# Order of the late attention and routing stages against the expert matmuls on TensorE, with the matching ScalarE step

A Trainium2 kernel in raw Bass, reviewed for correctness before it was run.

## The reference

~~~python
import numpy as np
import jax
import jax.numpy as jnp
def _softmax(x, axis=-1):
    return jax.nn.softmax(x, axis=axis)
def _gelu(x):
    return jax.nn.gelu(x, approximate=True)
def _silu(x):
    return jax.nn.silu(x)
def _sigmoid(x):
    return jax.nn.sigmoid(x)
def _layernorm(x, axis=-1, eps=1e-05):
    m = jnp.mean(x, axis=axis, keepdims=True)
    v = jnp.var(x, axis=axis, keepdims=True)
    return (x - m) / jnp.sqrt(v + eps)
def _scatter_add(tgt, idx, src, axis=0):
    return tgt.at[idx].add(src)
def _segment_sum(src, seg, n):
    return jax.ops.segment_sum(src, seg, n)
kernel_name = 'mk_adaln_d2_jaxref_r8_079e14'
def setup_inputs(seed: int=0):
    np.random.seed(seed)
    _w = jnp.asarray
    def _L0_attn_setup():
        import jax, jax.numpy as jnp
        import numpy as np
        LN_EPS = 1e-05
        key = jax.random.key(seed)
        ks = jax.random.split(key, 7)
        B, L, D, N = (8, 256, 128, 16)
        x = jax.random.normal(ks[0], (B, L, D), jnp.float32)
        A = jax.random.normal(ks[1], (D, N, N), jnp.float32) * (0.2 / np.sqrt(N))
        Bp = jax.random.normal(ks[2], (D, N), jnp.float32)
        Cp = jax.random.normal(ks[3], (D, N), jnp.float32)
        Dp = jax.random.normal(ks[4], (D,), jnp.float32)
        Wg = jax.random.normal(ks[5], (D, D), jnp.float32) / np.sqrt(D)
        bg = jnp.zeros((D,), jnp.float32)
        gamma = jnp.ones((D,), jnp.float32)
        beta = jnp.zeros((D,), jnp.float32)
        return dict(x=x, A=A, Bp=Bp, Cp=Cp, Dp=Dp, Wg=Wg, bg=bg, gamma=gamma, beta=beta)
    _L0_attn_in = _L0_attn_setup()
    def _L0_ffn_setup():
        import jax, jax.numpy as jnp
        import numpy as np
        NUM_EXPERTS = 8
        D_MODEL = 128
        D_OUT = 128
        key = jax.random.key(seed)
        ks = jax.random.split(key, 5)
        B, S = (2, 256)
        x = jax.random.normal(ks[0], (B, S, D_MODEL), dtype=jnp.float32)
        gate_w = jax.random.normal(ks[1], (D_MODEL, NUM_EXPERTS), dtype=jnp.float32) * 0.02
        gate_b = jnp.zeros((NUM_EXPERTS,), dtype=jnp.float32)
        expert_w = jax.random.normal(ks[2], (NUM_EXPERTS, D_MODEL, D_OUT), dtype=jnp.float32) * 0.02
        expert_b = jnp.zeros((NUM_EXPERTS, D_OUT), dtype=jnp.float32)
        return {'x': x, 'gate_w': gate_w, 'gate_b': gate_b, 'expert_w': expert_w, 'expert_b': expert_b}
    _L0_ffn_in = _L0_ffn_setup()
    _L0_c = _w((lambda *s: np.random.randn(*s).astype(np.float32) * 0.05)(16, 128))
    _L0_wmod = _w((lambda *s: np.random.randn(*s).astype(np.float32) * 0.05)(128, 6 * 128) * 128 ** (-0.5))
    def _L1_attn_setup():
        import jax, jax.numpy as jnp
        import numpy as np
        D_MODEL = 128
        N_HEADS = 16
        D_HEAD = D_MODEL // N_HEADS
        key = jax.random.key(seed)
        ks = jax.random.split(key, 5)
        B, S = (1, 256)
        x = jax.random.normal(ks[0], (B, S, D_MODEL), dtype=jnp.float32)
        lim = float(np.sqrt(6.0 / (2 * D_MODEL)))
        def w(k):
            return jax.random.uniform(k, (D_MODEL, D_MODEL), jnp.float32, -lim, lim)
        return {'x': x, 'Wq': w(ks[1]), 'bq': jnp.zeros((D_MODEL,), jnp.float32), 'Wk': w(ks[2]), 'bk': jnp.zeros((D_MODEL,), jnp.float32), 'Wv': w(ks[3]), 'bv': jnp.zeros((D_MODEL,), jnp.float32), 'Wo': w(ks[4]), 'bo': jnp.zeros((D_MODEL,), jnp.float32)}
    _L1_attn_in = _L1_attn_setup()
    def _L1_ffn_setup():
        import jax, jax.numpy as jnp
        import numpy as np
        B, S, D = (1, 256, 128)
        I = 256
        E = 8
        K = 2
        LIMIT = 7.0
        ALPHA = 1.702
        EPS = 1e-05
        def _swiglu(h):
            x_glu = jnp.minimum(h[..., ::2], LIMIT)
            x_lin = jnp.clip(h[..., 1::2], -LIMIT, LIMIT)
            return x_glu * jax.nn.sigmoid(ALPHA * x_glu) * (x_lin + 1.0)
        def _moe(t, gate_w, gate_b, mlp1_w, mlp1_b, mlp2_w, mlp2_b):
            T = t.shape[0]
            logits = t @ gate_w + gate_b
            top_v, top_i = jax.lax.top_k(logits, K)
            probs = jax.nn.softmax(top_v, axis=-1)
            w = jnp.zeros((T, E), t.dtype).at[jnp.arange(T)[:, None], top_i].set(probs)
            def body(acc, ew):
                w1, b1, w2, b2, we = ew
                h = _swiglu(t @ w1 + b1)
                y = h @ w2 + b2
                return (acc + we[:, None] * y, None)
            acc0 = jnp.zeros((T, t.shape[1]), t.dtype)
            acc, _ = jax.lax.scan(body, acc0, (mlp1_w, mlp1_b, mlp2_w, mlp2_b, w.T))
            return acc
        key = jax.random.key(seed)
        ks = jax.random.split(key, 4)
        s = 0.02
        return {'x': jax.random.normal(ks[0], (B, S, D), jnp.float32), 'norm_scale': jnp.ones((D,), jnp.float32), 'gate_w': jax.random.normal(ks[1], (D, E), jnp.float32) * s, 'gate_b': jnp.zeros((E,), jnp.float32), 'mlp1_w': jax.random.normal(ks[2], (E, D, 2 * I), jnp.float32) * s, 'mlp1_b': jnp.zeros((E, 2 * I), jnp.float32), 'mlp2_w': jax.random.normal(ks[3], (E, I, D), jnp.float32) * s, 'mlp2_b': jnp.zeros((E, D), jnp.float32)}
    _L1_ffn_in = _L1_ffn_setup()
    _L1_c = _w((lambda *s: np.random.randn(*s).astype(np.float32) * 0.05)(16, 128))
    _L1_wmod = _w((lambda *s: np.random.randn(*s).astype(np.float32) * 0.05)(128, 6 * 128) * 128 ** (-0.5))
    _d = {'L0_attn_x': _L0_attn_in['x'], 'L0_attn_A': _L0_attn_in['A'], 'L0_attn_Bp': _L0_attn_in['Bp'], 'L0_attn_Cp': _L0_attn_in['Cp'], 'L0_attn_Dp': _L0_attn_in['Dp'], 'L0_attn_Wg': _L0_attn_in['Wg'], 'L0_attn_bg': _L0_attn_in['bg'], 'L0_attn_gamma': _L0_attn_in['gamma'], 'L0_attn_beta': _L0_attn_in['beta'], 'L0_ffn_gate_w': _L0_ffn_in['gate_w'], 'L0_ffn_gate_b': _L0_ffn_in['gate_b'], 'L0_ffn_expert_w': _L0_ffn_in['expert_w'], 'L0_ffn_expert_b': _L0_ffn_in['expert_b'], 'L0_c': _L0_c, 'L0_wmod': _L0_wmod, 'L1_attn_Wq': _L1_attn_in['Wq'], 'L1_attn_bq': _L1_attn_in['bq'], 'L1_attn_Wk': _L1_attn_in['Wk'], 'L1_attn_bk': _L1_attn_in['bk'], 'L1_attn_Wv': _L1_attn_in['Wv'], 'L1_attn_bv': _L1_attn_in['bv'], 'L1_attn_Wo': _L1_attn_in['Wo'], 'L1_attn_bo': _L1_attn_in['bo'], 'L1_ffn_norm_scale': _L1_ffn_in['norm_scale'], 'L1_ffn_gate_w': _L1_ffn_in['gate_w'], 'L1_ffn_gate_b': _L1_ffn_in['gate_b'], 'L1_ffn_mlp1_w': _L1_ffn_in['mlp1_w'], 'L1_ffn_mlp1_b': _L1_ffn_in['mlp1_b'], 'L1_ffn_mlp2_w': _L1_ffn_in['mlp2_w'], 'L1_ffn_mlp2_b': _L1_ffn_in['mlp2_b'], 'L1_c': _L1_c, 'L1_wmod': _L1_wmod}
    _x0 = _d['L0_attn_x']
    _d['L0_attn_x'] = jax.random.normal(jax.random.fold_in(jax.random.key(seed), 1), (16, 512, 128), dtype=_x0.dtype)
    del _x0
    return _d
def reference(L0_attn_x, L0_attn_A, L0_attn_Bp, L0_attn_Cp, L0_attn_Dp, L0_attn_Wg, L0_attn_bg, L0_attn_gamma, L0_attn_beta, L0_ffn_gate_w, L0_ffn_gate_b, L0_ffn_expert_w, L0_ffn_expert_b, L0_c, L0_wmod, L1_attn_Wq, L1_attn_bq, L1_attn_Wk, L1_attn_bk, L1_attn_Wv, L1_attn_bv, L1_attn_Wo, L1_attn_bo, L1_ffn_norm_scale, L1_ffn_gate_w, L1_ffn_gate_b, L1_ffn_mlp1_w, L1_ffn_mlp1_b, L1_ffn_mlp2_w, L1_ffn_mlp2_b, L1_c, L1_wmod):
    def _L0_attn_ref(x, A, Bp, Cp, Dp, Wg, bg, gamma, beta):
        import jax, jax.numpy as jnp
        import numpy as np
        LN_EPS = 1e-05
        gate = jax.nn.sigmoid(jnp.einsum('bld,ed->ble', x, Wg) + bg)
        xg = x * gate
        Bsz, L, D = xg.shape
        N = A.shape[-1]
        def step(s, xt):
            s = jnp.einsum('bdn,dnm->bdm', s, A) + xt[..., None] * Bp
            y = jnp.einsum('bdn,dn->bd', s, Cp) + Dp * xt
            return (s, y)
        s0 = jnp.zeros((Bsz, D, N), xg.dtype)
        _, ys = jax.lax.scan(step, s0, jnp.moveaxis(xg, 1, 0))
        y = jnp.moveaxis(ys, 0, 1) + xg
        mu = jnp.mean(y, axis=-1, keepdims=True)
        var = jnp.var(y, axis=-1, keepdims=True)
        return (y - mu) * jax.lax.rsqrt(var + LN_EPS) * gamma + beta
    def _L0_ffn_ref(x, gate_w, gate_b, expert_w, expert_b):
        import jax, jax.numpy as jnp
        import numpy as np
        NUM_EXPERTS = 8
        D_MODEL = 128
        D_OUT = 128
        orig_shape = x.shape
        xt = x.reshape(-1, D_MODEL)
        logits = xt @ gate_w + gate_b
        gates = jax.nn.softmax(logits, axis=-1)
        sel = jnp.argmax(gates, axis=-1)
        onehot = jax.nn.one_hot(sel, NUM_EXPERTS, dtype=xt.dtype)
        y_all = jnp.einsum('td,edh->eth', xt, expert_w) + expert_b[:, None, :]
        out = jnp.einsum('te,eth->th', onehot, y_all)
        return out.reshape(*orig_shape[:-1], D_OUT)
    def _L1_attn_ref(x, Wq, bq, Wk, bk, Wv, bv, Wo, bo):
        import jax, jax.numpy as jnp
        import numpy as np
        D_MODEL = 128
        N_HEADS = 16
        D_HEAD = D_MODEL // N_HEADS
        B, S, _ = x.shape
        H, d = (N_HEADS, D_HEAD)
        q = x @ Wq.T + bq
        k = x @ Wk.T + bk
        v = x @ Wv.T + bv
        def to_z(t):
            return t.reshape(B, S, H, d).transpose(0, 2, 1, 3).reshape(B * H, S, d)
        q = jax.nn.softplus(to_z(q))
        k = jax.nn.softplus(to_z(k))
        v = to_z(v)
        kv = jnp.cumsum(k[:, :, :, None] * v[:, :, None, :], axis=1)
        k1 = jnp.cumsum(k, axis=1)
        num = jnp.einsum('zsD,zsDe->zse', q, kv)
        den = jnp.sum(q * k1, axis=-1, keepdims=True)
        out = num / den
        out = out.reshape(B, H, S, d).transpose(0, 2, 1, 3).reshape(B, S, H * d)
        return out @ Wo.T + bo
    def _L1_ffn_ref(x, norm_scale, gate_w, gate_b, mlp1_w, mlp1_b, mlp2_w, mlp2_b):
        import jax, jax.numpy as jnp
        import numpy as np
        B, S, D = (1, 256, 128)
        I = 256
        E = 8
        K = 2
        LIMIT = 7.0
        ALPHA = 1.702
        EPS = 1e-05
        def _swiglu(h):
            x_glu = jnp.minimum(h[..., ::2], LIMIT)
            x_lin = jnp.clip(h[..., 1::2], -LIMIT, LIMIT)
            return x_glu * jax.nn.sigmoid(ALPHA * x_glu) * (x_lin + 1.0)
        def _moe(t, gate_w, gate_b, mlp1_w, mlp1_b, mlp2_w, mlp2_b):
            T = t.shape[0]
            logits = t @ gate_w + gate_b
            top_v, top_i = jax.lax.top_k(logits, K)
            probs = jax.nn.softmax(top_v, axis=-1)
            w = jnp.zeros((T, E), t.dtype).at[jnp.arange(T)[:, None], top_i].set(probs)
            def body(acc, ew):
                w1, b1, w2, b2, we = ew
                h = _swiglu(t @ w1 + b1)
                y = h @ w2 + b2
                return (acc + we[:, None] * y, None)
            acc0 = jnp.zeros((T, t.shape[1]), t.dtype)
            acc, _ = jax.lax.scan(body, acc0, (mlp1_w, mlp1_b, mlp2_w, mlp2_b, w.T))
            return acc
        Bx, Sx, Dx = x.shape
        ms = jnp.mean(x * x, axis=-1, keepdims=True)
        t = (x * jax.lax.rsqrt(ms + EPS) * norm_scale).reshape(Bx * Sx, Dx)
        y = _moe(t, gate_w, gate_b, mlp1_w, mlp1_b, mlp2_w, mlp2_b)
        return x + y.reshape(Bx, Sx, Dx)
    x = L0_attn_x
    mod = (_silu(L0_c) @ L0_wmod).reshape(L0_c.shape[0], 6, 1, -1)
    sa, ca, ga, sb, cb, gb = (mod[:, 0], mod[:, 1], mod[:, 2], mod[:, 3], mod[:, 4], mod[:, 5])
    ga = (2 * (ga >= 0) - 1) * jnp.maximum(jnp.abs(ga), 0.25)
    gb = (2 * (gb >= 0) - 1) * jnp.maximum(jnp.abs(gb), 0.25)
    h = _layernorm(x, axis=-1) * (1 + ca) + sa
    x = x + ga * _L0_attn_ref(h, L0_attn_A, L0_attn_Bp, L0_attn_Cp, L0_attn_Dp, L0_attn_Wg, L0_attn_bg, L0_attn_gamma, L0_attn_beta)
    h = _layernorm(x, axis=-1) * (1 + cb) + sb
    x = x + gb * _L0_ffn_ref(h, L0_ffn_gate_w, L0_ffn_gate_b, L0_ffn_expert_w, L0_ffn_expert_b)
    mod = (_silu(L1_c) @ L1_wmod).reshape(L1_c.shape[0], 6, 1, -1)
    sa, ca, ga, sb, cb, gb = (mod[:, 0], mod[:, 1], mod[:, 2], mod[:, 3], mod[:, 4], mod[:, 5])
    ga = (2 * (ga >= 0) - 1) * jnp.maximum(jnp.abs(ga), 0.25)
    gb = (2 * (gb >= 0) - 1) * jnp.maximum(jnp.abs(gb), 0.25)
    h = _layernorm(x, axis=-1) * (1 + ca) + sa
    x = x + ga * _L1_attn_ref(h, L1_attn_Wq, L1_attn_bq, L1_attn_Wk, L1_attn_bk, L1_attn_Wv, L1_attn_bv, L1_attn_Wo, L1_attn_bo)
    h = _layernorm(x, axis=-1) * (1 + cb) + sb
    x = x + gb * _L1_ffn_ref(h, L1_ffn_norm_scale, L1_ffn_gate_w, L1_ffn_gate_b, L1_ffn_mlp1_w, L1_ffn_mlp1_b, L1_ffn_mlp2_w, L1_ffn_mlp2_b)
    return x
_drawn_inputs = setup_inputs
def setup_inputs(seed=0):
    import zlib
    import numpy as np
    out = dict(_drawn_inputs(seed))
    spreads = {'L0_attn_bg': (0.0, 0.762),
     'L0_attn_gamma': (1.0, 0.2),
     'L0_attn_beta': (0.0, 0.334),
     'L0_ffn_gate_b': (0.0, 0.1),
     'L0_ffn_expert_b': (0.0, 0.34),
     'L1_attn_bq': (0.0, 2.0),
     'L1_attn_bk': (0.0, 2.0),
     'L1_attn_bv': (0.0, 0.317),
     'L1_attn_bo': (0.0, 0.356),
     'L1_ffn_norm_scale': (1.0, 0.6),
     'L1_ffn_gate_b': (0.0, 0.8),
     'L1_ffn_mlp1_b': (0.0, 0.8),
     'L1_ffn_mlp2_b': (0.0, 0.515)}
    factors = {'L1_attn_Wq': 8.0,
     'L1_attn_Wk': 6.232,
     'L1_ffn_gate_w': 3.849,
     'L1_ffn_mlp1_w': 8.0,
     'L1_ffn_mlp2_w': 7.757}
    for name, (base, spread) in spreads.items():
        noise = np.random.default_rng([zlib.crc32(name.encode()), seed]).standard_normal(out[name].shape)
        drawn = base * np.exp(spread * noise) if base else spread * noise
        out[name] = jnp.asarray(drawn.astype(out[name].dtype))
    for name, factor in factors.items():
        out[name] = (out[name] * factor).astype(out[name].dtype)
    return out
~~~

## The kernel before

This version passed the check below.

Parts that the change does not touch are left out, as marked.

~~~python
from contextlib import ExitStack
import concourse.bass as bass
from concourse import mybir
from concourse.alu_op_type import AluOpType as ALU
F32 = mybir.dt.float32
BF16 = mybir.dt.bfloat16
I32 = mybir.dt.int32
U32 = mybir.dt.uint32
ACT = mybir.ActivationFunctionType
AX = mybir.AxisListType
P = 128
D = 128
C = 4
N = 16
R = 8
G = D // R
H = 16
HD = D // H
E = 8
I2 = 512
U = 4
EPS = 1e-5
LEVELS = 7
NOWHERE = 1e6
CON = {}
for _name, _width in (("ident", P), ("upto", P), ("before", P), ("ones", P), ("group_of", R), ("head_of", H), ("iota", E), ("powers", E), ("token", 16), ("restart", 128), ("minus_half", 16)):
    CON[_name] = (sum(w for _, w in CON.values()), _width)
CON_W = sum(w for _, w in CON.values())
ROWS = ("ga_gamma", "ga_beta", "cb1", "sb1", "gb1")
def build(nc, a, out):
    B = a["x"].shape[0]
    NI = B // U
    TILES = B * C
    rows_dram = nc.dram_tensor("rows_dram", [B, len(ROWS) * D], F32).ap()
    taps_dram = nc.dram_tensor("taps_dram", [D, 2 * P], F32)
    ctx = ExitStack()
    names_used = []
    with ctx:
        def sb(name, shape, dt=F32, scope=ctx):
            names_used.append(name)
            return scope.enter_context(nc.sbuf_tensor(f"{name}_{len(names_used)}", shape, dt))
        phase_sems = []
        passed = nc.alloc_semaphore(name="passed")
        def sem(name):
            phase_sems.append(nc.alloc_semaphore(name=name))
# ... lines 46 to 56 left out
        ps = ctx.enter_context(nc.psum_tensor("ps", [P, 8, 512], F32))
# ... lines 58 to 70 left out
        TO_STATE, CARRY, TO_OUT = range(3)
# ... lines 72 to 74 left out
        with ExitStack() as sc:
            QR = 4
            Q = QR * N
            HALVES = P // Q
            FOURS = 4
            GQ = G // FOURS
            TQ = P // FOURS
            NB = 8
            SLOTS = FOURS * LEVELS
# ... lines 84 to 155 left out
            EARLY = 3
# ... lines 157 to 161 left out
            with nc.Block() as block:
# ... lines 163 to 403 left out
                def _(pe):
# ... lines 405 to 416 left out
                    for lv in range(LEVELS):
# ... lines 418 to 420 left out
                        for q in range(FOURS):
                            slot = FOURS * lv + q
                            if lv:
                                pe.wait_ge(s_sqc, slot - FOURS + 1)
                                pe.wait_ge(s_sqtc, slot - FOURS + 1)
                            if lv == 2 and q == FOURS - 1:
                                pe.wait_ge(s_modv, 2)
                            for which, (left, right) in enumerate(((power_t, power), (power, power_t))):
                                for n in range(GQ):
                                    g = GQ * q + n
                                    for j in range(HALVES):
                                        width = m + Q if lv < LEVELS - 1 or which == j == 0 else m
                                        if which and j and lv == LEVELS - 1:
                                            nc.tensor.matmul(ps[of_half(j), 2 * q + 1, n * P + m:n * P + m + Q], power_t[of_half(j), g, m:m + Q],
                                                             power[of_half(j), g, m:m + Q], start=True, stop=True)
# ... lines 436 to 496 left out
        with ExitStack() as sc:
            TS = B * C
            QR = 4
            Q = QR * N
            QUADS = P // Q
# ... lines 502 to 541 left out
            with nc.Block() as block:
# ... lines 543 to 561 left out
                def _(dve):
                    nc.vector.tensor_reduce(odd[:, :], k("group_of").rearrange("p (j q) -> p q j", q=QR), AX.X, ALU.add).then_inc(s_od, 1)
                    dve.wait_ge(s_od, 1)
                    def body(g, steps):
                        for v in steps:
# ... lines 567 to 579 left out
                            if g.exists(v - 2):
                                u = (v - 2) % U
                                g.done("out_ps", v - 6)
                                g.done("carried1", v - 2)
                                if g.i == 0 or v < 2 and g.i == 1:
                                    dve.wait_ge(s_z, g.i * U + v - 1)
                                for c in range(1, C):
# ... lines 587 to 636 left out
        NT = U * C
        with ExitStack() as sc:
            W = 4
            K3 = 3 * E
            hot_dram = nc.dram_tensor("hot_dram", [W, E, C * P], BF16).ap()
# ... lines 642 to 670 left out
            TURN, BACK, LOGIT, HOT = 2, 3, 4, 5
# ... lines 672 to 678 left out
            AHEAD, BEHIND = 6, 2
# ... lines 680 to 695 left out
            with nc.Block() as block:
# ... lines 697 to 953 left out
                def _(pe):
                    def turn(w):
                        if exists(w):
# ... lines 957 to 960 left out
                            last.then_inc(s["turned"], 1)
                    def logits(w):
                        if exists(w):
                            done(pe, "lg", w - 1)
# ... lines 965 to 992 left out
                    pe.wait_ge(s["weights"], 6 * 16)
                    turn(0); logits(0); turn(1); turn_hot(0); logits(1); turn_hot(1); bias(0); product(0, 0); product(0, 1); product(0, 2)
                    product(0, 3); product(0, 4); turn(2); product(0, 5); product(0, 6); logits(2); product(0, 7); bias(1); turn(3)
                    product(1, 0); turn_hot(2); turn_back(0); logits(3); turn(4); product(1, 1); product(1, 2); product(1, 3)
                    product(1, 4); turn_hot(3); logits(4); product(1, 5); product(1, 6); product(1, 7); bias(2); product(2, 0)
                    product(2, 1); product(2, 2); product(2, 3); product(2, 4); turn_back(1); turn(5); product(2, 5); product(2, 6)
                    turn_hot(4); product(2, 7); bias(3); product(3, 0); turn(6); product(3, 1); logits(5); product(3, 2); product(3, 3)
                    turn_back(2); product(3, 4); product(3, 5); turn_hot(5); product(3, 6); product(3, 7); bias(4); product(4, 0); turn(7)
                    product(4, 1); logits(6); product(4, 2); product(4, 3); turn_back(3); product(4, 4); product(4, 5); turn_hot(6)
                    product(4, 6); product(4, 7); bias(5); product(5, 0); turn(8); product(5, 1); logits(7); product(5, 2); product(5, 3)
                    turn_back(4); product(5, 4); product(5, 5); turn_hot(7); product(5, 6); product(5, 7); bias(6); product(6, 0); turn(9)
                    product(6, 1); logits(8); product(6, 2); product(6, 3); turn_back(5); product(6, 4); product(6, 5); turn_hot(8)
                    product(6, 6); product(6, 7); bias(7); product(7, 0); turn(10); product(7, 1); logits(9); product(7, 2); product(7, 3)
                    turn_back(6); product(7, 4); product(7, 5); turn_hot(9); product(7, 6); product(7, 7); bias(8); product(8, 0)
                    turn(11); product(8, 1); logits(10); product(8, 2); product(8, 3); turn_back(7); product(8, 4); product(8, 5)
                    turn_hot(10); product(8, 6); product(8, 7); bias(9); product(9, 0); turn(12); product(9, 1); logits(11); product(9, 2)
                    product(9, 3); turn_back(8); product(9, 4); product(9, 5); turn_hot(11); product(9, 6); product(9, 7); bias(10)
                    product(10, 0); turn(13); product(10, 1); logits(12); product(10, 2); product(10, 3); turn_back(9); product(10, 4)
                    product(10, 5); turn_hot(12); product(10, 6); product(10, 7); bias(11); product(11, 0); turn(14); product(11, 1)
                    logits(13); product(11, 2); product(11, 3); turn_back(10); product(11, 4); product(11, 5); turn_hot(13)
                    product(11, 6); product(11, 7); bias(12); logits(14); product(12, 0); product(12, 1); product(12, 2); turn(15)
                    turn_back(11); product(12, 3); turn_hot(14); logits(15); product(12, 4); product(12, 5); product(12, 6)
                    product(12, 7); bias(13); turn_hot(15); product(13, 0); product(13, 1); product(13, 2); product(13, 3); product(13, 4)
                    product(13, 5); product(13, 6); turn_back(12); product(13, 7); bias(14); product(14, 0); product(14, 1)
# ... lines 1017 to 1020 left out
        QK = 2 * D
        VE = HD + 1
        PAY = D + 4
        S = 2
        SP = S * P
        CAP = B * C * P + SP
        rows_of = nc.dram_tensor("rows_of", [E * CAP, PAY], F32).ap()
        I1 = I2 // 2
        NF = I2 // P
        room = xg[:, :, :].rearrange("p d t -> p (d t)")
        V = 8
        GT = 4
        AW = 10
        FT = 32
        YW = 16
        assert 2 * C * P * AW - E * (SP - 1) > (FT - 1) * SP
        BT = -(-(2 * TILES // S + E - 1) // V) * V
        NP = BT // V
        parts = nc.dram_tensor("parts", [(2 * TILES + S * BT) * P, D], F32).ap()
# ... lines 1040 to 1060 left out
        with ExitStack() as sc:
# ... lines 1062 to 1078 left out
            W = 4
            PB = 8
            KB = 3
# ... lines 1082 to 1136 left out
            XT, YB, HB = V * S * PAY, YW * S * D, C * D
            GN = (BT - FT) * E
# ... lines 1139 to 1142 left out
            SCATTERS = 2 * C
            NUM = 4
            Q_PS, K_PS, V_PS = 5, 6, 7
            DEN, X_TURN, STATE = 5, 5, 5
            WO, SPREAD, PAY_TURN, RANK = 6, 6, 6, 6
            BACK, K1, LOGIT = 7, 7, 7
            GROUPS = P // (2 * H)
            DP = 2 * H * (C - 1)
# ... lines 1151 to 1156 left out
            WC = 4
# ... lines 1158 to 1168 left out
            ROUND = 5
            ROUNDS = 4
            PADS = 4
            PLAN = 18
            X_PS, Y_PS, H_PS = 0, 1, 2
            Q = 8
# ... lines 1175 to 1219 left out
            with nc.Block() as block:
# ... lines 1221 to 1304 left out
                def _(pool):
# ... lines 1306 to 1370 left out
                    for v in range(ROUNDS * ROUND):
# ... lines 1372 to 1376 left out
                        if at == 4:
                            for i in range(SCATTERS if r == ROUNDS - 1 else SCATTERS // 2):
                                send(B - 4 + r, i)
                        if at == 0 and r:
                            for i in range(SCATTERS // 2, SCATTERS):
                                send(B - 5 + r, i)
                        if v >= 3 and v % 2:
                            place_rows(placed_rows)
                            placed_rows += 1
# ... lines 1386 to 1392 left out
                def _(act):
# ... lines 1394 to 1519 left out
                                    last = nc.scalar.activation(junk[:, c, :], h_of(w)[:, c, :], ACT.Square, scale=D ** -0.5, accum_out=ms[w % 2][:, c:c + 1])
                            last.then_inc(s["sq"], 1)
                    def feat(w):
                        if exists(w):
                            need(act, "turned", w + 1)
                            need(act, "k_ps", w - 1)
                            need(act, "q_ps", w - 1)
                            need(act, "v_ps", w - 1)
                            nc.scalar.activation(f_t[w % 2][:, :], ps[:, X_TURN, :], ACT.Identity, bias=mod_t[:, SA1, w:w + 1],
                                                 scale=mod_t[:, CA1, w:w + 1]).then_inc(s["feat"], 1)
                    def normed(w):
                        if exists(w):
                            need(act, "sh", w + 1)
                            if w < B - 2:
                                need(act, "pay", w - 1)
                                need(act, "gx", w - 1)
                            for c in range(C):
                                last = nc.scalar.activation(h_of(w)[:, c, :], tile(w, c), ACT.Identity, bias=sh[w % 2][:, c:c + 1], scale=rv[w % 2][:, c:c + 1])
                            last.then_inc(s["normed"], 1)
                    def logits_kept(w):
                        if exists(w):
                            need(act, "lg_ps", w + 1)
                            need(act, "lg_back", w)
                            nc.scalar.activation(lg_t[:, :], ps[:, LOGIT, 0:P], ACT.Copy).then_inc(s["lg_t"], 1)
                    def turned_pay(w):
                        if exists(w):
                            need(act, "pay_ps", w + 1)
                            need(act, "lg_ps", w)
                            nc.scalar.activation(p_t[:, :], ps[:, PAY_TURN, :], ACT.Copy).then_inc(s["pay_t"], 1)
                    nc.scalar.preload_act_table_set("natural_log_exp_and_others")
                    for n in range(B + 4):
                        abs_keys(n - 3)
                        exponentials(n - 3)
                        ones_added(n - 3)
                        relu_keys(n - 3)
                        values(n - 3)
                        variance_log(n - 6)
                        variance_root(n - 6)
                        logits_kept(n - 8)
                        squares(n - 7)
                        logarithm(n - 3)
                        square_log(n - 7)
                        square_root(n - 7)
                        projected(n - 5)
                        feat(n - 2)
                        weigh(n - 8)
                        spread(n - 4)
                        payload(n - 7)
                        turned_pay(n - 7)
                        norm0(n)
                        abs_queries(n - 2)
                        normed(n - 6)
                        relu_queries(n - 2)
                    nc.scalar.preload_act_table_set("gelu_apprx_sigmoid_and_others")
                    projected(B - 1)
                    act.wait_ge(s["place"], 1)
                    act.wait_ge(s["weights"], 3 * 16)
                    need(act, "den", B)
                    need(act, "turned", B)
                    def drain(v):
                        r, at = divmod(v, ROUND)
                        if r >= ROUNDS:
                            return
                        if at == 0:
                            logits_kept(B - 4 + r)
                            squares(B - 3 + r)
                        if at == 2:
                            normed(B - 2 + r)
                            weigh_late(B - 4 + r)
                            payload(B - 3 + r)
                        if at == 3:
                            turned_pay(B - 3 + r)
                    def turned(v):
                        if v < BT:
                            done(act, "h_ps", v - 2)
                            done(act, "x_ps", v)
                            nc.scalar.activation(x_t[v % 2][:, :], ps[:, X_PS, 0:SP], ACT.Copy, scale=ns[:, :]).then_inc(m["x_t"], 1)
                    ahead = pack_of(act, 0)
                    turned(0)
                    for v in range(BT + 2):
                        if v % V == 0:
                            packed = ahead
                        turned(v + 1)
                        if v < BT:
                            e = expert_of(act, packed, v)
                            bank = H_PS + 2 * (v % 2)
                            done(act, "hg_ps", v)
                            if v < 2:
                                need(act, "red", B * C)
                            for f in range(2):
                                last = nc.scalar.activation(glu[v % 2][:, f, :], ps[:, bank, f * SP:(f + 1) * SP], ACT.Relu,
                                                            bias=b1[:, bass.ds(e * NF + f, 1)], scale=-1.0)
                            last.then_inc(m["glu"], 1)
                            done(act, "a", v - 2)
                            done(act, "glu", v)
                            nc.scalar.activation(gs[v % 2][:, :, :], glu[v % 2][:, :, :], ACT.Gelu_apprx_sigmoid, bias=limit[:, :], scale=-1.0).then_inc(m["gs"], 1)
                        drain(v)
                        if v % V == V - 2 and v + 2 < BT:
                            act.wait_ge(s["place"], 3 if v + 2 >= FT else 1)
                            ahead = pack_of(act, v + 2)
                        if v >= 2:
                            u = (v - 2) % YW
                            grouped(act, "dest", v - 2)
                            rows_out(act, v - 2 - YW)
                            done(act, "y_ps", v - 2)
                            for c in range(S):
                                last = nc.scalar.activation(yw[u][:, c, :], ps[:, Y_PS, c * D:(c + 1) * D], ACT.Copy, scale=own[:, 2, u, c:c + 1])
                            last.then_inc(m["yw"], 1)
                    for b in range(B):
                        act.wait_ge(s_total, b + 1)
                        act.dma_start(out[b].rearrange("(c p) d -> p c d", p=P), x_tok[:, b * C:(b + 1) * C, :]).then_inc(s_done, 16)
                    act.wait_ge(s_done, 16 * B)
                @block.vector
                def _(dve):
                    nc.vector.memset(one[:, :], 1.0)
                    nc.vector.memset(bk3[:, :, :], 0.0)
                    nc.vector.tensor_scalar(which[:, 0:1], k("token", 3)[:, 0:1], 1.0, None, ALU.min)
                    nc.vector.tensor_scalar(which[:, 1:2], k("token", 3)[:, 0:1], -1.0, 0.0, ALU.add, ALU.max).then_inc(s["init"], 1)
                    for j in range(2):
                        last = nc.vector.memset(v1[j][:, :, HD:VE, :], 1.0)
                    last.then_inc(s["init"], 1)
                    nc.vector.memset(far[:, :, :], 0.0).then_inc(s["padrow"], 1)
                    dve.wait_ge(s["init"], 2)
                    dve.wait_ge(s["first"], 3 * 16)
                    for j in range(2):
                        nc.vector.tensor_copy(bkh[:, :], bkf[:, :]).then_inc(s["split"], 1)
                        dve.wait_ge(s["split"], 3 * j + 1)
                        nc.vector.tensor_scalar(bkr[:, :], bkh[:, :], which[:, j:j + 1], None, ALU.mult).then_inc(s["split"], 1)
                        dve.wait_ge(s["split"], 3 * j + 2)
                        nc.vector.tensor_tensor(bkf[:, :], bkf[:, :], bkr[:, :], ALU.subtract).then_inc(s["split"], 1)
                        dve.wait_ge(s["split"], 3 * j + 3)
                    nc.vector.tensor_copy(bk3[0:3, :, :], bkf[:, :].unsqueeze(1).to_broadcast([3, C, D])).then_inc(s["split"], 1)
                    nc.vector.memset(b2x[:, :], 0.0)
                    dve.wait_ge(m["bias"], 16)
                    for j in range(2):
                        nc.vector.tensor_copy(b2h[:, :], b2f[:, :]).then_inc(m["split"], 1)
                        dve.wait_ge(m["split"], 3 * j + 1)
                        nc.vector.tensor_scalar(b2r[:, :], b2h[:, :], which[:, j:j + 1], None, ALU.mult).then_inc(m["split"], 1)
                        dve.wait_ge(m["split"], 3 * j + 2)
                        nc.vector.tensor_tensor(b2f[:, :], b2f[:, :], b2r[:, :], ALU.subtract).then_inc(m["split"], 1)
                        dve.wait_ge(m["split"], 3 * j + 3)
# ... lines 1661 to 1767 left out
                    def added(w):
                        if exists(w):
                            need(dve, "gx", w + 1)
                            nc.vector.tensor_tensor(seq(w), seq(w), gx[w % 2][:, :, :], ALU.add).then_inc(s["x4"], 1)
                    def logits(w):
                        if exists(w):
                            need(dve, "lg_back", w + 1)
# ... lines 1775 to 1902 left out
                    for n in range(B + 1):
# ... lines 1904 to 1909 left out
                        if n == B:
                            experts_of_tiles(False)
                        logits(n - 5)
                        largest(n - 5)
                        chosen(n - 5)
# ... lines 1915 to 1935 left out
                    done_early()
                    def drain(v):
                        r, at = divmod(v, ROUND)
                        if v == 0:
                            residual(B - 1)
                        if v == 1:
                            moments(B - 1)
                        if r < ROUNDS and at == 1:
                            shifted(B - 2 + r)
                            logits(B - 4 + r)
                            largest(B - 4 + r)
                            chosen(B - 4 + r)
                        if r < ROUNDS and at == 3:
                            placed(B - 4 + r)
                            modulated(B - 2 + r)
# ... lines 1951 to 1995 left out
                    for v in range(BT):
# ... lines 1997 to 2005 left out
                        last.then_inc(m["lin"], 1)
                        if v % V == V - 2 and v + 2 < BT:
                            dve.wait_ge(s["place"], 3 if v + 2 >= FT else 1)
                            ahead = pack_of(dve, v + 2)
                        if v < ROUNDS * ROUND and v % ROUND == 3:
                            ranked(B - 4 + v // ROUND)
                        product(v)
                        if v % GT == 0:
                            weights_and_places(v)
                        drain(v)
                    def summed(b):
                        dve.wait_ge(s_in[b % Q], 16 * (NP + b // Q + 1))
# ... lines 2018 to 2031 left out
                def _(pe):
                    issued = dict.fromkeys(("turned", "queries", "states", "denominators", "keys", "spread", "projected", "turn_pay", "ranks", "values", "first_cum", "back", "logits", "logits_back"), 0)
                    def keys(w):
                        if exists(w):
# ... lines 2036 to 2064 left out
                    def values(w):
                        if exists(w):
# ... lines 2067 to 2070 left out
                            need(pe, "qd", issued["first_cum"])
                            need(pe, "lg_t", issued["logits"])
                            need(pe, "lg", issued["logits_back"])
                            issued["values"] += 1
# ... lines 2075 to 2086 left out
                    def reduced(w, c):
                        if exists(w):
# ... lines 2089 to 2097 left out
                            for half, chosen_heads in enumerate((low_heads, high_heads)):
                                for j in range(GROUPS):
                                    last = nc.tensor.matmul(ps[2 * H * j:2 * H * (j + 1), NUM, c * P:(c + 1) * P], chosen_heads[:, :], qc[g % 2][:, 2 * j + half, :],
                                                            start=(c == 0 and half == 0), stop=(half == 1))
                            last.then_inc(s["red"], 1)
                    def turned(w):
# ... lines 2104 to 2158 left out
                    def back(w):
                        if exists(w):
                            need(pe, "v", issued["values"])
                            need(pe, "x3", issued["back"])
                            need(pe, "qd", issued["first_cum"])
                            need(pe, "lg_t", issued["logits"])
                            need(pe, "lg", issued["logits_back"])
                            issued["back"] += 1
# ... lines 2167 to 2183 left out
                    def first_cum(w):
                        if exists(w):
                            need(pe, "v", issued["values"])
                            need(pe, "x3", issued["back"])
                            need(pe, "qd", issued["first_cum"])
                            need(pe, "lg_t", issued["logits"])
                            need(pe, "lg", issued["logits_back"])
                            issued["first_cum"] += 1
# ... lines 2192 to 2215 left out
                    def ranks(w):
                        if exists(w):
# ... lines 2218 to 2228 left out
                            nc.tensor.matmul(to, earlier[:, :], taken[w % 2][:, :, 1:C + 1], start=True, stop=False)
                            last = nc.tensor.matmul(to, one[:, :], upto_now[w % 2][:, :, 0:C], start=False, stop=True)
                            if w in (AW - 1, B - 1):
                                last = nc.tensor.matmul(ps[:, RANK, C * E:C * E + E], one[:, :], upto_now[w % 2][:, :, C], start=True, stop=True)
                            last.then_inc(s["rank_ps"], 1)
                    def logits(w):
                        if exists(w):
                            if w == 0:
                                pe.wait_ge(s["weights"], 3 * 16)
                                pe.wait_ge(s["init"], 3)
                            need(pe, "v", issued["values"])
                            need(pe, "x3", issued["back"])
                            need(pe, "qd", issued["first_cum"])
                            need(pe, "lg_t", issued["logits"])
                            need(pe, "lg", issued["logits_back"])
                            issued["logits"] += 1
                            need(pe, "pay_t", w + 1)
                            for c in range(C):
                                last = nc.tensor.matmul(ps[2 * H * c:2 * H * (c + 1), LOGIT, 0:P], gw[:, :], p_t[:, c * P:(c + 1) * P], start=True, stop=True)
                            last.then_inc(s["lg_ps"], 1)
                    def logits_back(w):
                        if exists(w):
                            need(pe, "v", issued["values"])
                            need(pe, "x3", issued["back"])
                            need(pe, "qd", issued["first_cum"])
                            need(pe, "lg_t", issued["logits"])
                            need(pe, "lg", issued["logits_back"])
                            issued["logits_back"] += 1
                            need(pe, "lg_t", w + 1)
                            nc.tensor.transpose(ps[:, LOGIT, 0:P], lg_t[:, :], ident).then_inc(s["lg_back"], 1)
                    for n in range(B + 2):
                        logits_back(n - 6)
                        turned(n)
                        sums(n - 2, 2)
                        reduced(n - 2, 0)
                        reduced(n - 2, 1)
                        back(n - 3)
                        spread(n - 2)
                        states(n - 1)
                        ranks(n - 6)
                        sums(n - 2, 3)
                        turn_pay(n - 5)
                        first_cum(n - 1)
                        queries(n)
                        reduced(n - 2, 2)
                        reduced(n - 2, 3)
                        keys(n)
                        sums(n - 1, 0)
                        denominators(n - 1)
                        values(n)
                        sums(n - 1, 1)
                        logits(n - 5)
                        projected(n - 2)
                    pe.wait_ge(s["place"], 1)
                    need(pe, "qc", B * C)
                    need(pe, "att", B)
                    need(pe, "rden", B)
                    def turn(v):
                        if v < BT:
                            done(pe, "x_t", v - 1)
                            rows_in(pe, v)
                            for c in range(S):
                                last = nc.tensor.transpose(ps[:, X_PS, c * P:(c + 1) * P], xt[:, v % V, c, 0:D], ident)
                            last.then_inc(m["x_ps"], 1)
                    def drain(v):
                        r, at = divmod(v, ROUND)
                        if r >= ROUNDS:
                            return
                        if v == 0:
                            back(B - 1)
                        if at == 1:
                            logits_back(B - 4 + r)
                        if at == 2:
                            ranks(B - 4 + r)
                        if at == 3:
                            turn_pay(B - 3 + r)
                        if at == 4:
                            logits(B - 3 + r)
                    turn(0)
                    packed = before = None
                    for v in range(BT + 2):
                        turn(v + 1)
                        if v < BT:
                            bank = H_PS + 2 * (v % 2)
                            done(pe, "x_t", v)
                            pe.wait_ge(s_w1[v % WC], 16 * (v // WC + 1))
                            done(pe, "lin", v - 2)
                            done(pe, "glu", v - 2)
                            for f in range(NF):
                                last = nc.tensor.matmul(ps[:, bank + f // 2, (f % 2) * SP:(f % 2 + 1) * SP], w1c[v % WC][:, f * P:(f + 1) * P], x_t[v % 2][:, :],
                                                        start=True, stop=True)
                                if f == 1:
                                    last.then_inc(m["hg_ps"], 1)
                            last.then_inc(m["h_ps"], 1)
                        drain(v)
                        if v >= 2:
                            if (v - 2) % V == 0:
                                packed = ahead
                            e = expert_of(pe, packed, v - 2)
                            if v == 2:
                                pe.wait_ge(m["weights"], 16)
                                pe.wait_ge(m["split"], 7)
                            done(pe, "yw", v - 3)
                            done(pe, "a", v - 2)
                            nc.tensor.matmul(ps[:, Y_PS, 0:S * D].rearrange("p (c d) -> p c d", c=S), one[:, :],
                                             b2x[:, bass.ds(e * D, D)].unsqueeze(1).to_broadcast([P, S, D]), start=True, stop=False)
                            for c in range(S):
                                to = ps[:, Y_PS, c * D:(c + 1) * D]
                                for j in range(2):
                                    last = nc.tensor.matmul(to, act_t[v % 2][:, j, c * P:(c + 1) * P], w2[:, bass.ds(e * (2 * D) + j * D, D)],
                                                            start=False, stop=(c == S - 1 and j == 1))
                            last.then_inc(m["y_ps"], 1)
                        if v % V == 1 and v < BT:
                            pe.wait_ge(s["place"], 3 if v >= FT else 1)
                            ahead = pack_of(pe, v)
def constants():
    import numpy as np
    q = np.arange(P)
    parts = dict(
        ident=np.eye(P),
        upto=q[:, None] <= q[None],
        before=q[:, None] < q[None],
        ones=np.ones((P, P)),
        group_of=q[:, None] // N == np.arange(R)[None],
        head_of=q[:, None] // HD == np.arange(H)[None],
        iota=np.broadcast_to(np.arange(E), (P, E)),
        powers=np.broadcast_to(float(E) ** np.arange(E), (P, E)),
        token=q[:, None] + P * np.arange(16)[None],
        restart=np.broadcast_to(np.arange(128) % 16 > 0, (P, 128)),
        minus_half=np.full((P, 16), -0.5))
    return np.concatenate([parts[name] for name in CON], 1).astype(np.float32)
def layouts(i):
    import numpy as np
    def by_state(v):
        return v.reshape(G, R, N).transpose(1, 2, 0).reshape(P, G)
    mats = i["L0_attn_A"].reshape(G, R, N, N)
    w1, b1 = i["L1_ffn_mlp1_w"], i["L1_ffn_mlp1_b"]
    tiles = i["L0_attn_x"].shape[0] * C
    return dict(
        con=constants(),
        numbers=np.arange(-(-(2 * tiles + E - 1) // 8) * 8).astype(np.float32),
        x=i["L0_attn_x"],
        A=mats.transpose(1, 2, 0, 3), A_t=mats.transpose(1, 3, 0, 2),
        B_col=by_state(i["L0_attn_Bp"]), C_col=by_state(i["L0_attn_Cp"]), D_col=i["L0_attn_Dp"].reshape(G, R).T,
        Wg_t=i["L0_attn_Wg"].T, bg=i["L0_attn_bg"][:, None],
        gamma=i["L0_attn_gamma"], beta=i["L0_attn_beta"], bo=i["L1_attn_bo"][:, None],
        c_t=np.stack([i["L0_c"].T, i["L1_c"].T], 1), wmod=np.stack([i["L0_wmod"], i["L1_wmod"]], 1),
        gw0=i["L0_ffn_gate_w"], gb0=i["L0_ffn_gate_b"], ew0=i["L0_ffn_expert_w"].transpose(1, 0, 2), eb0=i["L0_ffn_expert_b"],
        Wqkv_t=np.concatenate([i["L1_attn_Wq"].T, i["L1_attn_Wk"].T, i["L1_attn_Wv"].T], 1),
        bqkv=np.concatenate([i["L1_attn_bq"], i["L1_attn_bk"], i["L1_attn_bv"]]), Wo_t=i["L1_attn_Wo"].T,
        ns=i["L1_ffn_norm_scale"], gw1=i["L1_ffn_gate_w"], gb1=i["L1_ffn_gate_b"],
        w1=np.concatenate([w1[:, :, 0::2], w1[:, :, 1::2]], 2).transpose(1, 0, 2),
        b1=np.concatenate([b1[:, 0::2], b1[:, 1::2]], 1),
        w2=i["L1_ffn_mlp2_w"].reshape(E, 2, P, D).transpose(2, 0, 1, 3), b2=i["L1_ffn_mlp2_b"])
def kernel(**inputs):
    import numpy as np
    import concourse.bacc as bacc
    from concourse.bass_utils import run_bass_kernel_spmd
    nc = bacc.Bacc("TRN2", target_bir_lowering=False, num_devices=1)
    arrays, args = {}, {}
    for name, v in layouts({n: np.asarray(v) for n, v in inputs.items()}).items():
        arrays[f"in_{name}_dram"] = np.ascontiguousarray(v)
        args[name] = nc.dram_tensor(f"in_{name}_dram", v.shape, mybir.dt.from_np(v.dtype), kind="ExternalInput").ap()
    shape = inputs["L0_attn_x"].shape
    out = nc.dram_tensor("out_0_dram", shape, F32, kind="ExternalOutput").ap()
# ... lines 2394 to 2397 left out
~~~

## The change

The tail of the layer-1 attention and routing pipeline is interleaved with the expert loop through `drain(v)`. This version issues TensorE's share of that tail before the trip's expert matmuls, so the small transposes and logits start earlier and the engines that consume them wait less. To match, `turn_pay` and `turned_pay` move to the fifth trip of each round, and the payload logits move to the first trip of the next round. The order of the tail stages among themselves stays as it was.

~~~diff
--- before.py
+++ after.py
@@ -1586,9 +1586,9 @@
                         if at == 2:
                             normed(B - 2 + r)
                             weigh_late(B - 4 + r)
                             payload(B - 3 + r)
-                        if at == 3:
+                        if at == 4:
                             turned_pay(B - 3 + r)
                     def turned(v):
                         if v < BT:
                             done(act, "h_ps", v - 2)
@@ -2295,20 +2295,21 @@
                         if r >= ROUNDS:
                             return
                         if v == 0:
                             back(B - 1)
+                        if at == 0 and r:
+                            logits(B - 4 + r)
                         if at == 1:
                             logits_back(B - 4 + r)
                         if at == 2:
                             ranks(B - 4 + r)
-                        if at == 3:
+                        if at == 4:
                             turn_pay(B - 3 + r)
-                        if at == 4:
-                            logits(B - 3 + r)
                     turn(0)
                     packed = before = None
                     for v in range(BT + 2):
                         turn(v + 1)
+                        drain(v)
                         if v < BT:
                             bank = H_PS + 2 * (v % 2)
                             done(pe, "x_t", v)
                             pe.wait_ge(s_w1[v % WC], 16 * (v // WC + 1))
@@ -2319,9 +2320,8 @@
                                                         start=True, stop=True)
                                 if f == 1:
                                     last.then_inc(m["hg_ps"], 1)
                             last.then_inc(m["h_ps"], 1)
-                        drain(v)
                         if v >= 2:
                             if (v - 2) % V == 0:
                                 packed = ahead
                             e = expert_of(pe, packed, v - 2)
~~~

## The check

The check is the build for the chip, then a run in the instruction-level simulator with its race detector on. The run must end, and the outputs must be finite and agree with the reference within bounds. The ways it can end:

A. it passes
B. a data race: two accesses to the same memory (SBUF, PSUM or DRAM) that nothing orders, a PSUM bank conflict among them
C. a semaphore race: a wait that different increments can meet, or an increment or clear that is not ordered with a wait and can change what the wait sees
D. deadlock or hang: instructions wait on each other for ever, whether the build finds the cycle, the simulator stops, or the run times out
E. NaN or inf turns up in an output or on the way
F. wrong values: finite, but they differ from the reference by more than the check allows
G. a read of memory that was never written or still holds another tile's data, or an access out of bounds
H. the build refuses the kernel: no space, an operand or instruction that the hardware rules do not allow, or a check of the builder such as low-precision accumulation
I. the chip stops the program with an error

## The review, before the run

The inputs give B = 16 and ROUND = 5, and `drain` on TensorE and ScalarE covers trips 0 to 19. TensorE and ScalarE each run their own stream in order, so a wait blocks everything behind it on that engine. TensorE's trip is now `turn(v+1)`, `drain(v)`, expert matmuls, `b2x`/`w2` products. ScalarE's trip is unchanged: `turned(v+1)`, `glu`, `gs`, `drain(v)`, then `yw`.

**Trip counts of the moved stages.** `logits(B - 4 + r)` at `at == 0 and r` gives tiles 13, 14, 15 at v = 5, 10, 15. The old form gave the same tiles at v = 4, 9, 14, and its fourth call, for tile 16, did not exist. `turn_pay(B - 3 + r)` and `turned_pay(B - 3 + r)` give tiles 13 to 15 at v = 4, 9, 14. Nothing is lost or doubled.

**Bank 6 (PAY_TURN, RANK).** The order is still ranks(12), turn_pay(13), ranks(13). `ranked(12)` on VectorE runs at v = 3 behind `lin(3)`. A `turn_pay` placed ahead of the h matmuls at v = 3 could have blocked on it. Moving it to v = 4 closes that, assuming the hidden body waits for `ranked`.

**Bank 7 (LOGIT, BACK).** The order is still back(15), logits_back(12), logits(13), logits_back(13). The guards on `v`, `x3`, `qd`, `lg_t` and `lg` are kept, so no new bank conflict is visible. The expert loop uses banks 0 to 5, apart from these.

**Steady trips.**
- `logits(13)` at v = 5 waits for `pay_t` 14, from ScalarE's drain(4). That needs only TensorE's trip 4.
- `logits_back(13)` at v = 6 waits for `lg_t` 14, from ScalarE's drain(5). That sits behind `hg_ps` of trip 5, which is already issued.
- `ranks(13)` at v = 7 needs the selection from VectorE's drain(6), which needs trip 6. These close.
- `p_t` is protected by `need(act, "lg_ps", w)`.

**Trip 0 deserves the least trust.** `if v == 0: back(B - 1)` was not moved to a later trip, yet it now precedes the first h matmuls. Its body holds `need(pe, "lg_t", issued["logits"])`.

- TensorE's main loop is `for n in range(B + 2)` with `logits(n - 5)`, so it issues logits for tiles 0 to 12. `issued["logits"]` is 13, and back(15) waits for `lg_t` ≥ 13.
- ScalarE's main loop is `for n in range(B + 4)` with `logits_kept(n - 8)`, so it reaches only tile 11 and leaves `lg_t` at 12.
- The thirteenth increment is `logits_kept(B - 4 + r)` in ScalarE's drain at v = 0.
- In ScalarE's trip 0 that drain stands behind `done(act, "hg_ps", v)`, `glu` and `gs`.
- `hg_ps` is first incremented by the f == 1 matmul of TensorE's trip 0, which now stands behind `drain(0)` and so behind back(15).

TensorE waits for `lg_t` 13 and ScalarE waits for `hg_ps` 1; each increment lies behind the other engine's wait. Before the change the h matmuls of trip 0 came first, so ScalarE could reach its drain. No other writer of `lg_t` or `hg_ps` is shown.

The other visible guards of back(15) are met. `lg` needs 12, and VectorE's `logits(n - 5)` over `range(B + 1)` gives 12. `turn(1)` needs the copy of tile 0, which ScalarE makes before its loop.

**Values, dtypes, shapes.** Operands, regions and start flags are untouched, so numerics and uninitialised reads are unchanged as long as the waits hold. Nothing in the edit gives the builder a new operand form to refuse.

The doubt left is the hidden text of `need` and `done`. Their uses, such as `need(act, "lg_ps", w + 1)` and `done(pe, "x_t", v)`, fit only plain waits on counts.

Chances: A 4%, B 2%, C 1%, D 90%, E 0.5%, F 1%, G 0.5%, H 0.5%, I 0.5%.

Forecast: D

## The result

The version deadlocked.

~~~text
DeadlockException: Deadlock detected!
simulate(): machine quiescent with 7 timeline(s) still parked — deadlock:
  core 0 I-13405: parked on SemWait { wait: SyncWait { sync_type: semaphore, id: 216, ant_name: Some("p4_h_ps"), wait_mode: sem_ge_imm, wait_value: Some(1), wait_reg: None }, receive_overhead_ns: 11 }
  core 0 I-18356: parked on SemWait { wait: SyncWait { sync_type: semaphore, id: 162, ant_name: Some("p3_lg_t"), wait_mode: sem_ge_imm, wait_value: Some(13), wait_reg: None }, receive_overhead_ns: 12 }
  core 0 I-5312: parked on SemWait { wait: SyncWait { sync_type: semaphore, id: 216, ant_name: Some("p4_h_ps"), wait_mode: sem_ge_imm, wait_value: Some(1), wait_reg: None }, receive_overhead_ns: 0 }
  core 0 I-7812: parked on SemWait { wait: SyncWait { sync_type: semaphore, id: 155, ant_name: Some("p3_sq"), wait_mode: sem_ge_imm, wait_value: Some(14), wait_reg: None }, receive_overhead_ns: 35 }
  core 0 I-7814: parked on DeviceAcquire { device: Engine { engine: Pool, component: WAIT_STAGE }, role: OTHER, parts: DeviceParts { mask: 65535, mode: 0 } }
  core 0 I-7817: parked on DeviceAcquire { device: Engine { engine: Pool, component: WAIT_STAGE }, role: OTHER, parts: DeviceParts { mask: 65535, mode: 0 } }
  core 0 I-9534: parked on SemWait { wait: SyncWait { sync_type: semaphore, id: 215, ant_name: Some("p4_hg_ps"), wait_mode: sem_ge_imm, wait_value: Some(1), wait_reg: None }, receive_overhead_ns: 4 }
  Core 0: PE waits for ACT, ACT waits for PE.
  Core 0: PE is stuck at I-18356 (EventSemaphore, just before kernel.py:2169): p3_lg_t (Sem162) is 12 and must be >= 13. ACT I-9555 (Activation, kernel.py:1543) would add 1, but comes 8 instructions after I-9534, where ACT is stuck; 3 more instructions would add to it.
  Core 0: ACT is stuck at I-9534 (EventSemaphore, just before kernel.py:1610): p4_hg_ps (Sem215) is 0 and must be >= 1. PE I-18364 (Matmult, kernel.py:2319) would add 1, but comes 7 instructions after I-18356, where PE is stuck; 71 more instructions would add to it.
  Core 0: SP is stuck at I-5312 (RegisterAlu, just before kernel.py:1286): p4_h_ps (Sem216) is 0 and must be >= 1. PE I-18366 (Matmult, kernel.py:2319) would add 1, but comes 9 instructions after I-18356, where PE is stuck; 71 more instructions would add to it.
  Core 0: DVE is stuck at I-13405 (RegisterAlu, just before kernel.py:2004): p4_h_ps (Sem216) is 0 and must be >= 1. PE I-18366 (Matmult, kernel.py:2319) would add 1, but comes 9 instructions after I-18356, where PE is stuck; 71 more instructions would add to it.
[cut]
~~~

## The repair

A later version passed the same check. Against the failing version:

~~~diff
--- before.py
+++ after.py
@@ -1566,28 +1566,30 @@
                         spread(n - 4)
                         payload(n - 7)
                         turned_pay(n - 7)
                         norm0(n)
                         abs_queries(n - 2)
                         normed(n - 6)
                         relu_queries(n - 2)
                     nc.scalar.preload_act_table_set("gelu_apprx_sigmoid_and_others")
                     projected(B - 1)
+                    logits_kept(B - 4)
                     act.wait_ge(s["place"], 1)
                     act.wait_ge(s["weights"], 3 * 16)
                     need(act, "den", B)
                     need(act, "turned", B)
                     def drain(v):
                         r, at = divmod(v, ROUND)
                         if r >= ROUNDS:
                             return
                         if at == 0:
-                            logits_kept(B - 4 + r)
+                            if r:
+                                logits_kept(B - 4 + r)
                             squares(B - 3 + r)
                         if at == 2:
                             normed(B - 2 + r)
                             weigh_late(B - 4 + r)
                             payload(B - 3 + r)
                         if at == 4:
                             turned_pay(B - 3 + r)
                     def turned(v):
                         if v < BT:
~~~

## Which parts matter

Each of these was run through the same check:

- only the part of the repair at lines 1575 to 1575 (from `act.wait_ge(s["place"], 1)`) of the failing version: failed with a data race ("PsumBankConflict: PSUM bank conflict (core 0): DVE READ(ps) and the earlier Activation READ(ps) both use PSUM bank 7, partitions 0-31, and nothing orders them: the earlier instruction is Activation instruction #1014 and engine DVE is only synchronized with Activation instructions through #1013. Two engines may not access one 2048-byte PSUM bank within the same 32-partition quadrant at the same time, reads included and whether or not their bytes overlap (here partitions 0-127 on Activation and 0-127 on DVE): the bank is one single-ported RAM per partition")
- only the part of the repair at lines 1584 to 1584 (from `logits_kept(B - 4 + r)`) of the failing version: deadlocked, as before

## Why

**The fault.** TensorE's `drain(v)` was moved above the trip's expert matmuls, while ScalarE's `drain(v)` stayed below its wait for those matmuls. In trip 0 the two orders cannot both be met.

TensorE's stream after the change, in code order:
1. The main loop `for n in range(B + 2)` with B = 16 calls `logits(n - 5)` for tiles 0 to 12, so `issued["logits"]` is 13.
2. Then come `turn(0)`, `turn(1)` and `drain(0)`, which calls `back(B - 1)`. That holds `need(pe, "lg_t", issued["logits"])`, a wait for 13.
3. The matmuls of trip 0 come next. The second carries `last.then_inc(m["hg_ps"], 1)`.

ScalarE's stream, in code order:
1. The main loop `for n in range(B + 4)` calls `logits_kept(n - 8)` for tiles 0 to 11, which leaves `lg_t` at 12.
2. Trip 0 of the expert loop waits for `hg_ps` 1 before `glu`.
3. `drain(0)` comes after `glu` and `gs`. Its `logits_kept(B - 4 + r)` handles tile 12 and brings `lg_t` to 13.

TensorE's wait for `lg_t` stands before the matmul that raises `hg_ps`. ScalarE's wait for `hg_ps` stands before the copy that raises `lg_t`. Each engine holds what the other needs.

The tool reports this cycle: "PE waits for ACT, ACT waits for PE." It gives `p3_lg_t` as 12 against 13 and `p4_hg_ps` as 0 against 1. It also says "3 more instructions would add to it", which are the copies of tiles 13 to 15. Only `back(15)` waits for 13 among the calls of `back`. The main loop's last call, at n = 17, precedes `logits(12)` and asks for 12.

Two other waits follow from the cycle. SP and DVE wait for `p4_h_ps`, raised by the same blocked matmuls. The `p3_sq` wait for 14 needs `squares(13)`, since ScalarE's main loop reaches only tile 12; that call is also in ScalarE's `drain(0)`.

Before the change, the matmuls of trip 0 preceded `back(15)`, so ScalarE could reach its drain.

**The repair.** It moves the copy of tile 12. `logits_kept(B - 4)` now stands after `projected(B - 1)`, ahead of the expert loop, so `lg_t` reaches 13 without any expert matmul. Its own waits are satisfied by TensorE's main loop: `lg_ps` 13 from `logits(12)` and `lg_back` 12 from `logits_back(11)`, both at n = 17. The line `if r:` removes the old call for tile 12.

The runs of parts show that both edits are needed.
- With only `if r:`, tile 12 is never copied before the loop and the run deadlocks as before.
- With only the early copy, tile 12 is copied twice. ScalarE then reads bank 7 again in its `drain(0)` and raises `lg_t` once too often. That run failed with a bank 7 conflict between a ScalarE read and a VectorE read. The code makes the repeated copy the likely ScalarE read, possibly against `residual(15)`, since BACK is bank 7 too. The message names neither call.

Together the edits cure the cycle, because the increment now precedes the wait that blocked it. They keep TensorE's new order.

The moves of `turn_pay`, `turned_pay` and `logits` to other trips have no part in the deadlock. They do not act in trip 0, and the passing version keeps them. Moving TensorE's `drain(v)` back below the matmuls while keeping those moves is not run.

## On a chip

The kernel would hang on a chip too: the missing increments lie behind the waits in each engine's own program, and the run would end in a timeout. This rests on the code and on the Trainium skill's "Debugging Trainium Hangs", which lists an unsatisfiable set of semaphore waits as a cause of hangs; no chip run is shown.

## The review in hindsight

The review was right, and the deciding step was counting both main loops to their ends. `logits(n - 5)` over `range(B + 2)` issues 13 logits, while `logits_kept(n - 8)` over `range(B + 4)` makes 12 copies. It then placed the thirteenth copy behind ScalarE's `hg_ps` wait and the `hg_ps` matmul behind `back(15)`. The tool printed the same two semaphores with the same values.

One claim was wider than its evidence: "The other visible guards of back(15) are met." Only `lg` was counted there; `v`, `x3` and `qd` were not. The repaired version passes with those guards in place, so the claim does no harm to the forecast.

## What to carry to other kernels

When work moves earlier on one engine, list every wait in the moved work and find the trip and position at which the other engine makes the matching increment. Count the first trip after a software pipeline's main loop by itself, because the two engines' loops can end at different tiles. When a producer is hoisted to break such a cycle, remove its old call as well: here the run that kept the old call beside the hoisted one failed with a PSUM bank conflict.
